# A change to a kernel

A Trainium2 kernel in raw Bass. Each change is traced through the code before it is run; then its result is given, and at the end why.

## The inputs

The reference program's inputs, by name, type and shape:

~~~text
L0_attn_in_features: float32 [2, 2048, 256]
L0_attn_q_proj_weight: float32 [256, 256]
L0_attn_k_proj_weight: float32 [256, 256]
L0_attn_v_proj_weight: float32 [256, 256]
L0_attn_o_proj_weight: float32 [256, 256]
L0_ffn_router_DE: float32 [256, 8]
L0_ffn_w_in_shared_FD: float32 [512, 256]
L0_ffn_w_out_shared_DF: float32 [256, 512]
L0_ffn_w_swiglu_FD: float32 [512, 256]
L0_ffn_w_in_eDF: float32 [8, 256, 512]
L0_ffn_w_swiglu_eDF: float32 [8, 256, 512]
L0_ffn_w_out_eFD: float32 [8, 512, 256]
L1_attn_W: float32 [512, 256]
L1_ffn_W1: float32 [1024, 256]
L1_ffn_b1: float32 [1024]
L1_ffn_W2: float32 [256, 1024]
L1_ffn_b2: float32 [256]
~~~

## The kernel

This version passes the check below. Parts that the changes do not touch are left out, as marked.

~~~python
from contextlib import ExitStack, contextmanager
import concourse.bass as bass
from concourse import mybir
F32 = mybir.dt.float32
F32R = mybir.dt.float32r
BF16 = mybir.dt.bfloat16
I32 = mybir.dt.int32
ALU = mybir.AluOpType
ACT = mybir.ActivationFunctionType
AX = mybir.AxisListType
P = 128
BATCH, SEQ, D = 2, 2048, 256
TOK = BATCH * SEQ
DC = D // P
TILES = TOK // P
TB = 4
BT = TB * P
BLOCKS = TOK // BT
HEADS, DH = 16, D // 16
HG = 4
GROUPS = HEADS // HG
# ... lines 22 to 27 left out
EXPERTS, TOP_K, FF = 8, 2, 512
FC = FF // P
D_FF = 4 * D
# ... lines 31 to 37 stand in the diff
    return handle
def sems(k, stem, names):
    return [sem(k, f"{stem}_{n}") for n in names.split()]
# ... lines 41 to 47 left out
            def _(pool):
                for handle in k["used"]:
                    pool.sem_clear(handle)
def wait_past(eng, sem, value):
    if not isinstance(value, int) or value > 0:
        eng.wait_ge(sem, value)
def hold(eng, k, sem, value):
    eng.wait_ge(sem, value)
    eng.sem_inc(k["passed"], 1)
def is_first(i):
    return isinstance(i, int) and i == 0
def is_last(i, count):
    return isinstance(i, int) and i == count - 1
def at_least(value):
    return max(value, 0) if isinstance(value, int) else value
def over_blocks(eng, count, body):
    for j in range(2):
        body(j, j, 0)
    if count > 4:
        with eng.Fori(1, count // 2 - 1) as n:
            for j in range(2):
                body(2 * n + j, j, n)
    for j in range(2):
        body(count - 2 + j, j, count // 2 - 1)
# ... lines 72 to 97 left out
def phase_constants(k):
    nc = k["nc"]
    made, picked = sems(k, "constants", "made picked")
    with nc.Block() as block:
        @block.gpsimd
        def _(pool):
# ... lines 104 to 109 left out
            pool.affine_select(out=k["causal"][:, :], in_=k["causal"][:, :], compare_op=ALU.is_ge, fill=-3.0e38,
                               base=0, pattern=[[-1, P]], channel_multiplier=1).then_inc(picked, 1)
            pool.affine_select(out=k["ident"][:, :], in_=k["ident"][:, :], compare_op=ALU.not_equal, fill=1.0,
                               base=0, pattern=[[-1, P]], channel_multiplier=1).then_inc(picked, 1)
            pool.affine_select(out=k["head_sel"][:, :], in_=k["head_sel"][:, :], compare_op=ALU.is_ge, fill=0.0,
                               base=0, pattern=[[-DH, P // DH]], channel_multiplier=1).then_inc(picked, 1)
            pool.wait_ge(picked, 3)
            pool.affine_select(out=k["head_sel"][:, :], in_=k["head_sel"][:, :], compare_op=ALU.is_ge, fill=0.0,
                               base=DH - 1, pattern=[[DH, P // DH]], channel_multiplier=-1).then_inc(picked, 1)
# ... lines 119 to 140 left out
        last = dve.tensor_scalar(out(t), w["X"][:, bass.ds(first + TB * b + t, 1), :], w["moments"][:, j, t, 0:1],
                                 w["rstd"][:, j, t:t + 1], ALU.subtract, ALU.mult)
    last.then_inc(w["xn_ok"], 1)
def phase_qkv(k):
    nc, io = k["nc"], k["io"]
    with ExitStack() as mem:
        def sb(name, shape, dt):
            return mem.enter_context(nc.sbuf_tensor(name, shape, dt))
        def ps(name, shape, dt=F32):
            return mem.enter_context(nc.psum_tensor(name, shape, dt))
# ... lines 151 to 153 left out
        xn = sb("xn1", [P, 2, TB, D], F32)
# ... lines 155 to 164 left out
        over = sb("over", [1, 2, 8], F32)
        zeros = sb("shift_zeros", [P, HEADS * TOK * 3 // P], BF16)
# ... lines 167 to 208 left out
            def _(pool):
                pool.memset(zeros[:, :].bitcast(I32), 0).then_inc(zero_ok, 1)
                pool.wait_ge(zero_ok, 1)
                pool.memset(k["first_stacks"][1][SHIFT_ROWS:P], 1.0).then_inc(zero_ok, 1)
                pool.wait_ge(zero_ok, 2)
                def body(i, j, n):
                    pool.wait_ge(part2_ok, i + 1)
                    wait_past(pool, parts_out[j], 48 * n)
                    pool.tensor_tensor(part3[:, j], rest[:, j], part2[:, j], ALU.subtract).then_inc(part3_ok, 1)
                over_blocks(pool, BLOCKS, body)
# ... lines 219 to 352 left out
    for slots, dst, m in ((Q_SLOTS, Q, 0), (K_SLOTS, K, 1)):
# ... lines 354 to 356 left out
def phase_shift(k):
    nc, io = k["nc"], k["io"]
    QT = SEQ // P
    with ExitStack() as mem:
        def sb(name, shape, dt):
            return mem.enter_context(nc.sbuf_tensor(name, shape, dt))
# ... lines 363 to 378 left out
            def _(sp):
                with where_unsafe(sp):
                    load_stacks(sp, io, 0, 0, Q[:, :, :], K[:, :, :], loaded)
                    with sp.Fori(0, GROUPS - 1) as g:
                        for b in range(BATCH):
                            hold(sp, k, scores_ok, EACH * (BATCH * g + b + 1))
                            load_stacks(sp, io, g + b, 1 - b, Q[:, :, :], K[:, :, :], loaded)
                    sp.wait_ge(scores_ok, EACH * (UNITS - 1))
                    load_stacks(sp, io, GROUPS - 1, 1, Q[:, :, :], K[:, :, :], loaded)
                    sp.wait_ge(loaded, 16 * 12 * UNITS)
# ... lines 389 to 449 left out
def phase_attention(k):
    nc, io = k["nc"], k["io"]
# ... lines 452 to 459 left out
    with ExitStack() as mem:
        def sb(name, shape, dt):
            return mem.enter_context(nc.sbuf_tensor(name, shape, dt))
# ... lines 463 to 472 left out
        ones_ok, zero_ok, v_ok, scores_ok, exp_ok, mask_ok, pv_ok, sums_ok, turned_ok, inv_ok, result_ok = sems(
            k, "attention", "ones_ok zero_ok v_ok scores_ok exp_ok mask_ok pv_ok sums_ok turned_ok inv_ok result_ok")
# ... lines 475 to 478 left out
            def load(eng, u, g, j):
                load_stacks(eng, io, g, j, Q[j], K[j], loaded[j])
                load_shifts(eng, u, j)
# ... lines 482 to 485 left out
                def store(u, j, n):
                    for q in range(SLICES):
                        hold(sp, k, result_ok, SLICES * u + q + 1 + 2)
                        to = io["attended"].rearrange("g b (s t p) c -> (g b) s p t c", p=P, t=TB)
                        sp.dma_start(to[bass.ds(u, 1), q].rearrange("o p t c -> p (o t) c"),
                                     result[:, q % 2].rearrange("p t h d -> p t (h d)")).then_inc(stored[q % 2], 16)
# ... lines 492 to 502 left out
            def _(pool):
                pool.memset(K[1][SHIFT_ROWS:P], 1.0).then_inc(ones_ok, 1)
                pool.wait_ge(ones_ok, 1)
                with pool.Fori(0, UNITS // 2) as n:
                    for j in range(2):
                        u = 2 * n + j
                        for g in DIAG:
                            off = TILE_LIST[g][2]
                            block_of = probs[:, g % PROB_BUFS, :, off:off + P]
                            hold(pool, k, exp_ok, 2 * NT * u + 2 * g + 2 + 2)
                            pool.affine_select(out=block_of, in_=block_of, compare_op=ALU.is_ge, fill=0.0, base=0,
                                               pattern=[[0, HG], [1, P]], channel_multiplier=-1).then_inc(mask_ok, 1)
            @block.scalar
            def _(act):
                act.sem_inc(exp_ok, 2)
                with act.Fori(0, UNITS // 2) as n:
                    for j in range(2):
                        u = 2 * n + j
                        for g, (q, t, off) in enumerate(TILE_LIST):
                            for p in range(2):
                                s = 2 * g + p
                                if p == 0:
                                    act.wait_ge(pv_ok, NT * u + g + 1)
                                act.wait_ge(scores_ok, 2 * NT * u + s + 1)
                                act.activation(probs[:, g % PROB_BUFS, 2 * p:2 * p + 2, off:BT],
                                               ps_s[:, s % SCORE_BUFS, :, off:BT], ACT.Exp).then_inc(exp_ok, 1)
# ... lines 529 to 620 left out
def phase_tokens(k):
    nc, io = k["nc"], k["io"]
    FULL = [P, TB, EXPERTS, EXPERTS]
    RANKS, PLACES, CHOSEN = 12, 6, 7
    with ExitStack() as mem:
        def sb(name, shape, dt):
            return mem.enter_context(nc.sbuf_tensor(name, shape, dt))
        def ps(name, shape, dt=F32):
            return mem.enter_context(nc.psum_tensor(name, shape, dt))
# ... lines 630 to 633 left out
        rows = sb("attended_rows", [P, 2, TB, GROUPS, HG * DH], F32)
        aT_hi, aT_lo = sb("aT_hi", [P, DC, BT], F32R), sb("aT_lo", [P, DC, BT], F32R)
        xn = sb("xn2", [P, 2, TB, D], F32)
# ... lines 637 to 645 left out
        before = sb("before", [P, P], BF16)
        ones = sb("ones_square", [P, P], BF16)
        region_int = sb("region_int", [P, EXPERTS], I32)
        region = sb("region", [P, EXPERTS], F32)
        base = sb("next_row", [P, EXPERTS], F32)
        place = sb("place", [P, TB, EXPERTS], F32)
        picked = sb("picked", [P, TOP_K, TB, EXPERTS], F32)
# ... lines 653 to 665 stand in the diff
        tile_row = sb("tile_row_f", [1, SLOT_TILES], F32)
        end_row = sb("end_row", [1, EXPERTS], I32)
        wi_hi, wi_lo = sb("w_in_hi", [P, DC, FF], F32R), sb("w_in_lo", [P, DC, FF], F32R)
        wg_hi, wg_lo = sb("w_swiglu_hi", [P, DC, FF], F32R), sb("w_swiglu_lo", [P, DC, FF], F32R)
        wo_hi, wo_lo = sb("w_out_hi", [P, FC, D], F32R), sb("w_out_lo", [P, FC, D], F32R)
# ... lines 671 to 684 stand in the diff
        ps_b = ps("ps_places", [P, TB + 1, EXPERTS])
        norm = layer_norm(k, mem, "ln2")
# ... lines 687 to 694 stand in the diff
        mid_ok, gated_ok, silu_ok, h_ok, hi_ok, lo_ok, s_ok, s_used = sems(
            k, "shared", "mid_ok gated_ok silu_ok h_ok hi_ok lo_ok s_ok s_used")
        with nc.Block() as block:
            @block.sync
            def _(sp):
                def load(i):
                    b, t0 = i * BT // SEQ, i * BT % SEQ
                    for g in range(GROUPS):
                        sp.dma_start(rows[:, i % 2, :, g, :],
                                     io["attended"][g, b, t0:t0 + BT, :].rearrange("(t p) c -> p t c", p=P)
                                     ).then_inc(rows_in[i % 2], 16)
                sp.dma_start(w_raw[:, :, :], io["wo"].rearrange("(c p) n -> p c n", p=P)).then_inc(w_in, 16)
                load(0)
                sp.dma_start(r_raw[:, :, :], io["router"].rearrange("(c p) n -> p c n", p=P)).then_inc(w_in, 16)
# ... lines 709 to 721 stand in the diff
                                             ).then_inc(k["experts_in"], 16)
                sp.wait_ge(pad_ok, 1)
                for e in range(EXPERTS):
                    at = sp.value_load(end_row[0:1, e:e + 1], min_val=e * REGION, max_val=e * REGION + TOK)
                    sp.dma_start(io["slots_in"][bass.ds(at, P), :], zeros[:, :]).then_inc(pads_out, 16)
                sp.wait_ge(spare_ok, 16)
                sp.wait_ge(pads_out, 16 * EXPERTS)
            @block.gpsimd
            def _(pool):
                pool.memset(zeros[:, :], 0.0).then_inc(made, 1)
                pool.memset(lower[:, :, :], 1.0).then_inc(made, 1)
                pool.memset(higher[:, :, :], 1.0).then_inc(made, 1)
                pool.memset(before[:, :], 1.0).then_inc(made, 1)
                pool.memset(ones[:, :], 1.0).then_inc(made, 1)
# ... lines 736 to 742 stand in the diff
                                   pattern=[[-1, EXPERTS], [1, EXPERTS]], channel_multiplier=0).then_inc(made, 1)
                pool.affine_select(out=before[:, :], in_=before[:, :], compare_op=ALU.is_gt, fill=0.0, base=0,
                                   pattern=[[1, P]], channel_multiplier=-1).then_inc(made, 1)
                def low(b, f):
                    pool.wait_ge(hi_ok, FC * b + f + 1)
                    pool.tensor_tensor(h_lo[:, f], h[:, f % 2], h_hi[:, f].bitcast(F32), ALU.subtract
                                       ).then_inc(lo_ok, 1)
                def scatter(b, s):
                    r, t = s % TOP_K, s // TOP_K
                    pool.wait_ge(scaled_ok, TOP_K * TB * b + s + 1)
                    pool.indirect_dma_start(
                        out=io["slots_in"],
                        out_offset=bass.IndirectOffsetOnAxis(ap=k["slot"][:, r, TB * b + t:TB * b + t + 1], axis=0),
                        in_=scaled[:, s, :], in_offset=None).then_inc(scattered, 16)
                for b in range(BLOCKS + 1):
                    left = list(range(TOP_K * TB)) if b else []
                    if b:
                        pool.wait_ge(place_step, PLACES * b)
# ... lines 761 to 767 left out
                pool.wait_ge(scattered, 16 * TOP_K * TILES)
            @block.scalar
            def _(act):
                def gates(b):
                    act.wait_ge(rank_step, RANKS * b + RANKS)
                    wait_past(act, scaled_ok, at_least(TOP_K * TB * b))
                    act.activation(gate[:, :, :], score_of[:, :, :], ACT.Sigmoid).then_inc(gate_ok, 1)
# ... lines 775 to 798 left out
            def _(dve):
# ... lines 800 to 806 left out
                def rank_block(b):
                    local = 0
                    def link(op):
                        nonlocal local
                        local += 1
                        op.then_inc(rank_step, 1)
                        dve.wait_ge(rank_step, RANKS * b + local)
# ... lines 814 to 829 left out
                def chosen_scores(b):
                    local = CHOSEN
                    def link(op):
                        nonlocal local
                        local += 1
                        op.then_inc(rank_step, 1)
                        dve.wait_ge(rank_step, RANKS * b + local)
# ... lines 837 to 840 left out
                    wait_past(dve, gate_ok, b)
                    link(dve.tensor_reduce(score_of[:, :, :], picked[:, :, :, :], AX.X, ALU.add))
                    assert local == RANKS
                def place_block(b):
                    local = 0
                    def link(op):
                        nonlocal local
                        local += 1
                        op.then_inc(place_step, 1)
                        dve.wait_ge(place_step, PLACES * b + local)
                    dve.wait_ge(counted, b + 1)
                    link(dve.tensor_tensor(place[:, :, :], ps_b[:, 0:TB, :],
                                           base[:, :].unsqueeze(1).to_broadcast([P, TB, EXPERTS]), ALU.add))
                    link(dve.tensor_tensor(base[:, :], base[:, :], ps_b[:, TB, :], ALU.add))
                    for r in range(TOP_K):
                        link(dve.tensor_tensor(picked[:, r], is_rank[:, r], place[:, :, :], ALU.mult))
                    link(dve.tensor_reduce(place_of[:, :, :], picked[:, :, :, :], AX.X, ALU.add))
                    link(dve.tensor_copy(k["slot"][:, :, bass.ds(TB * b, TB)], place_of[:, :, :]))
                    assert local == PLACES
# ... lines 860 to 868 stand in the diff
                    nonlocal table
                    table += 1
                    op.then_inc(table_step, 1)
                    dve.wait_ge(table_step, table)
                def make_tables():
                    dve.tensor_copy(end_row[:, :], base[0:1, :]).then_inc(pad_ok, 1)
                    link(dve.tensor_tensor(count[:, :], base[:, :], region[:, :], ALU.subtract))
                    link(dve.tensor_scalar(padded[:, :], count[:, :], float(P - 1), None, ALU.add))
# ... lines 877 to 892 stand in the diff
                    link(dve.tensor_tensor(passed_end[:, :, :], tile_start[:, :].unsqueeze(2).to_broadcast(table_shape),
                                           ends[0:1, :].unsqueeze(1).to_broadcast(table_shape), ALU.is_ge))
                    link(dve.tensor_reduce(expert[:, :], passed_end[:, :, :], AX.X, ALU.add))
                    link(dve.tensor_scalar(k["tile_expert"][:, :], expert[:, :], float(EXPERTS - 1), None, ALU.min))
                    link(dve.tensor_tensor(skipped[:, :, :], passed_end[:, :, :],
                                           unused[0:1, :].unsqueeze(1).to_broadcast(table_shape), ALU.mult))
                    link(dve.tensor_reduce(tile_row[:, :], skipped[:, :, :], AX.X, ALU.add))
                    link(dve.tensor_tensor(tile_row[:, :], tile_row[:, :], tile_start[:, :], ALU.add))
                    link(dve.tensor_scalar(k["tile_place"][:, :], tile_row[:, :], 1.0 / P, None, ALU.mult))
                def step(i, j, n):
# ... lines 903 to 919 left out
                    if live(i - 1):
                        for f in range(FC):
# ... lines 922 to 925 left out
                            dve.tensor_tensor(h[:, f % 2], silu[:, f % 2], ps_g[:, :], ALU.mult).then_inc(h_ok, 1)
# ... lines 927 to 933 left out
                    if isinstance(i, int) and i == 0:
                        for n, (raw, hi, lo) in enumerate(zip(s_raws, (wi_hi, wg_hi, wo_hi), (wi_lo, wg_lo, wo_lo))):
                            dve.wait_ge(s_high, n + 1)
                            dve.tensor_tensor(lo[:, :, :], raw, hi[:, :, :].bitcast(F32), ALU.subtract
                                              ).then_inc(s_split, 1)
                dve.sem_inc(s_used, 2)
                dve.wait_ge(w_in, 32)
# ... lines 941 to 947 stand in the diff
                over_steps(dve, step)
            @block.tensor
            def _(pe):
                def turn_a(i, j, n):
                    pe.wait_ge(rows_in[j], 16 * GROUPS * (n + 1))
                    wait_past(pe, x_turn["lo_ok"], at_least(DC * (i - 1)))
                    turn_block(pe, a_turn, i, lambda t, c: rows[:, j, t, 2 * c:2 * c + 2, :].rearrange("p g c -> p (g c)"))
# ... lines 955 to 970 left out
                def scores(i, j):
                    pe.wait_ge(x_turn["lo_ok"], DC * i + DC)
                    wait_past(pe, rank_step, at_least(RANKS * (i - 1) + 2))
# ... lines 974 to 1010 left out
                def step(i, j, n):
# ... lines 1012 to 1019 left out
                    if live(i - 1):
                        scores(i - 1, 1 - j)
                        if isinstance(i, int) and i == 1:
                            pe.wait_ge(s_split, 3)
# ... lines 1024 to 1029 left out
def phase_experts(k):
    nc, io = k["nc"], k["io"]
    with ExitStack() as mem:
        def sb(name, shape, dt):
            return mem.enter_context(nc.sbuf_tensor(name, shape, dt))
        def ps(name, shape, dt=F32):
            return mem.enter_context(nc.psum_tensor(name, shape, dt))
# ... lines 1037 to 1043 stand in the diff
        hT = sb("slot_hT", [P, FC, P], F32)
        y = sb("slot_y", [P, 2, D], F32)
        ps_x, ps_h, ps_y = ps("ps_xT", [P, DC, P]), ps("ps_hT", [P, FC, P]), ps("ps_slot_y", [P, D])
        ps_m, ps_g = ps("ps_slot_mid", [P, 2, FF]), ps("ps_slot_gated", [P, 2, FF])
        w_in = sem(k, "experts_w_in")
# ... lines 1049 to 1055 stand in the diff
                if (n % 3 == 2) == own:
                    eng.wait_ge(w_high, n + 1)
                    eng.tensor_tensor(lo, lo.bitcast(F32), hi.bitcast(F32), ALU.subtract).then_inc(w_low, 1)
        with nc.Block() as block:
            @block.sync
            def _(sp):
                src = io["slots_in"].rearrange("(s p) d -> s p d", p=P)
                def load(i, j):
                    at = sp.value_load(k["tile_place"][0:1, bass.ds(i, 1)], min_val=0, max_val=SLOTS // P - 1)
                    sp.dma_start(rows[:, j, :], src[bass.ds(at, 1)].rearrange("o p d -> p (o d)")
                                 ).then_inc(rows_in[j], 16)
                load(0, 0)
                load(1, 1)
                for e in range(EXPERTS):
# ... lines 1070 to 1087 stand in the diff
            def _(act):
                def turned(i, j):
                    act.wait_ge(x_ok, i + 1)
                    wait_past(act, gated_ok, i)
                    act.activation(xT_hi[:, :, :], ps_x[:, :, :], ACT.Copy).then_inc(x_high, 1)
                def result(i, j, n):
                    act.wait_ge(yps_ok, i + 1)
                    wait_past(act, y_out[j], 16 * n)
                    act.activation(y[:, j], ps_y[:, :], ACT.Copy).then_inc(y_ok, 1)
                def body(i, j, n):
                    act.wait_ge(mid_ok, i + 1)
                    wait_past(act, h_ok, i)
                    act.activation(silu[:, :], ps_m[:, j], ACT.Silu).then_inc(silu_ok, 1)
                    if not is_last(i, SLOT_TILES):
                        turned(i + 1, 1 - j)
                    if not is_first(i):
                        result(i - 1, 1 - j, n - (1 - j))
                act.wait_ge(k["experts_in"], 16 * 2 * EXPERTS)
                for hi, lo in halves:
                    act.activation(hi, lo.bitcast(F32), ACT.Copy).then_inc(w_high, 1)
# ... lines 1108 to 1111 left out
            def _(dve):
# ... lines 1113 to 1116 left out
                def x_rest(i, j):
                    dve.wait_ge(x_high, i + 1)
                    dve.tensor_tensor(xT_lo[:, :, :], ps_x[:, :, :], xT_hi[:, :, :].bitcast(F32), ALU.subtract).then_inc(x_low, 1)
                def body(i, j, n):
                    if not is_first(i):
                        turned(i - 1, 1 - j)
                    dve.wait_ge(silu_ok, i + 1)
                    dve.wait_ge(gated_ok, i + 1)
                    dve.tensor_tensor(h[:, :], silu[:, :], ps_g[:, j], ALU.mult).then_inc(h_ok, 1)
                    if not is_last(i, SLOT_TILES):
                        x_rest(i + 1, 1 - j)
# ... lines 1128 to 1132 left out
            def _(pe):
# ... lines 1134 to 1163 left out
                def body(i, j, n):
                    e = expert_of(i)
                    pe.wait_ge(x_low, i + 1)
                    wait_past(pe, h_ok, at_least(i - 1))
                    expand(i, j, e, ps_m, wi_hi, wi_lo, mid_ok)
                    if not is_first(i):
                        turn_h(i - 1, 1 - j)
                    expand(i, j, e, ps_g, wg_hi, wg_lo, gated_ok)
                    if not is_last(i, SLOT_TILES):
                        turn_x(i + 1, 1 - j, n + j)
                    if not is_first(i):
                        contract(i - 1, 1 - j)
# ... lines 1176 to 1180 left out
SEQ_TILES = SEQ // P
SEQ_BLOCKS = SEQ // BT
def phase_keys(k, b):
    nc, io = k["nc"], k["io"]
    with ExitStack() as mem:
        def sb(name, shape, dt):
            return mem.enter_context(nc.sbuf_tensor(name + str(b), shape, dt))
        def ps(name, shape, dt=F32):
            return mem.enter_context(nc.psum_tensor(name + str(b), shape, dt))
        w_raw = sb("kv_raw", [P, DC, 2 * D], F32)
        w_hi, w_lo = sb("kv_hi", [P, DC, 2 * D], F32R), sb("kv_lo", [P, DC, 2 * D], F32R)
        back = None if b else sb("back", [P, 2, TOP_K, TB, D], F32)
        xn = sb("xn3", [P, SEQ_BLOCKS, TB, D], F32)
        ps_t, ps_k, ps_v = ps("ps_x3", [P, DC, BT]), ps("ps_k3", [P, DC, BT]), ps("ps_v3", [P, TB, D])
        if b:
            size, gamma = sb("abs_sum", [P, 2], F32), sb("gamma", [P, 2], F32)
# ... lines 1197 to 1201 left out
        w_in, w_split, sum_ok, k_ok, k_hi, k_lo, v_ok, v_hi, v_lo = sems(
            k, f"keys{b}", "w_in w_split sum_ok k_ok k_hi k_lo v_ok v_hi v_lo")
        back_in = [sems(k, f"back_in{b}_{n}", "even odd") for n in range(TOP_K)]
        mlp_in, size_ok, summed, ones_ok, gamma_ok = sems(k, f"ternary{b}", "mlp_in size_ok summed ones_ok gamma_ok")
        T0 = b * SEQ_TILES
        def v_rest(eng, i):
            for g in range(2):
                eng.wait_ge(v_hi, 2 * i + g + 1)
                t = TB * i + 2 * g
                full = v_raw[:, g] if b else ps_v[:, 2 * g:2 * g + 2, :]
                eng.tensor_tensor(k["v_lo"][:, t:t + 2, :], full, k["v_hi"][:, t:t + 2, :].bitcast(F32), ALU.subtract).then_inc(v_lo, 1)
# ... lines 1213 to 1219 stand in the diff
            @block.gpsimd
            def _(pool):
                def residual(i):
                    x = k["X"][:, T0 + TB * i:T0 + TB * i + TB, :]
                    pool.wait_ge(norm["xn_ok"], i + 1)
                    pool.tensor_tensor(x, x, xn[:, i], ALU.add).then_inc(k["residual_ok"], 1)
# ... lines 1226 to 1247 stand in the diff
                    high_parts(act, x_turn, i, lambda c: k["qT_hi"][:, c, i * BT:(i + 1) * BT])
                norm_root(act, norm, 0, 0)
                q_high(0)
                norm_root(act, norm, 1, 1)
                for i in range(SEQ_BLOCKS):
# ... lines 1253 to 1269 left out
                if b:
                    act.wait_ge(mlp_in, 32)
                    for m in range(2):
                        if m:
                            act.wait_ge(size_ok, m)
                        act.activation(absolute[:, :], k["mlp_raw"][m].rearrange("p c n -> p (c n)"), ACT.Abs,
                                       accum_out=size[:, m:m + 1]).then_inc(size_ok, 1)
            @block.vector
            def _(dve):
                def normed(i):
                    j = i % 2
# ... lines 1281 to 1287 stand in the diff
                    norm_apply(dve, norm, i, j, lambda t: xn[:, i, t:t + 1, :], T0)
                def split():
# ... lines 1290 to 1301 left out
                for i in range(SEQ_BLOCKS):
                    at = slice(i * BT, (i + 1) * BT)
                    for c in range(DC):
                        dve.wait_ge(k_hi, DC * i + c + 1)
                        dve.tensor_tensor(k["kT_lo"][:, c, at], ps_k[:, c], k["kT_hi"][:, c, at].bitcast(F32),
                                          ALU.subtract).then_inc(k_lo, 1)
# ... lines 1308 to 1313 left out
                if b:
                    dve.wait_ge(summed, 1)
                    dve.tensor_scalar(gamma[:, :], ps_g[:, :], 1.0 / (D * D_FF), EPS, ALU.mult, ALU.add).then_inc(gamma_ok, 1)
                    dve.wait_ge(gamma_ok, 1)
                    for n, sign in enumerate((0.5, -0.5)):
                        dve.tensor_scalar(k["half_gamma"][:, n, :], gamma[:, :], sign, None, ALU.mult).then_inc(gamma_ok, 1)
            @block.tensor
            def _(pe):
# ... lines 1322 to 1345 left out
                if b:
                    pe.wait_ge(ones_ok, 1)
                    pe.wait_ge(size_ok, 2)
                    pe.matmul(ps_g[:, :], ones[:, :], size[:, :], start=True, stop=True).then_inc(summed, 1)
CUTS = SEQ_TILES // 4
CUT = D * D_FF // P // CUTS
def phase_attend(k, b):
    nc, io = k["nc"], k["io"]
    with ExitStack() as mem:
        def sb(name, shape, dt):
            return mem.enter_context(nc.sbuf_tensor(name + str(b), shape, dt))
        def ps(name, shape, dt=F32):
            return mem.enter_context(nc.psum_tensor(name + str(b), shape, dt))
# ... lines 1359 to 1366 left out
        back = None if b else sb("next_back", [P, TOP_K, SEQ_TILES, D], F32)
        ps_s, ps_t, ps_o = ps("ps_s3", [P, SEQ]), ps("ps_p3", [P, 2, TB, P]), ps("ps_o3", [P, 2, BT])
        s_ok, masked_ok, chunk_ok, top_ok, neg_ok, exp_ok = sems(
            k, f"attend{b}", "s_ok masked_ok chunk_ok top_ok neg_ok exp_ok")
        t_ok, hi_ok, lo_ok, pv_ok, total_ok, inv_ok, used_ok = sems(
# ... lines 1372 to 1375 left out
        back_in = [] if b else sems(k, "next_rows_in", "first second third fourth")
        T0 = b * SEQ_TILES
        PARTS = [(q, g, min(TB, q + 1 - g)) for q in range(SEQ_TILES) for g in range(0, q + 1, TB)]
# ... lines 1379 to 1405 stand in the diff
                    m, at = n // 2 // CUTS, n // 2 % CUTS * CUT
                    raw = k["mlp_raw"][m].rearrange("p c n -> p (c n)")[:, at:at + CUT]
# ... lines 1408 to 1416 left out
                def soften(q):
                    for n in OF[q]:
                        _, g, m = PARTS[n]
                        dve.wait_ge(s_ok, n + 1)
                        if n == OF[q][-1]:
                            diag = ps_s[:, q * P:(q + 1) * P]
                            dve.tensor_tensor(diag, diag, k["causal"][:, :], ALU.add).then_inc(masked_ok, 1)
# ... lines 1424 to 1426 left out
                    dve.wait_ge(chunk_ok, OF[q][-1] + 1)
                    dve.tensor_reduce(top[:, q:q + 1], chunk_top[:, q, 0:len(OF[q])], AX.X, ALU.max).then_inc(top_ok, 1)
                    dve.wait_ge(top_ok, q + 1)
                    dve.tensor_scalar(neg_top[:, q:q + 1], top[:, q:q + 1], -1.0, None, ALU.mult).then_inc(neg_ok, 1)
                def lows(n):
                    dve.wait_ge(hi_ok, n + 1)
                    m = PARTS[n][2]
                    dve.tensor_tensor(pT_lo[:, n % 2, 0:m], ps_t[:, n % 2, 0:m], pT_hi[:, n % 2, 0:m].bitcast(F32),
                                      ALU.subtract).then_inc(lo_ok, 1)
# ... lines 1436 to 1456 left out
            def _(act):
# ... lines 1458 to 1466 left out
                def high(n):
# ... lines 1468 to 1523 left out
def phase_mlp(k):
    nc, io = k["nc"], k["io"]
    FC4 = D_FF // P
    with ExitStack() as mem:
        def sb(name, shape, dt):
            return mem.enter_context(nc.sbuf_tensor(name, shape, dt))
        def ps(name, shape, dt=F32):
            return mem.enter_context(nc.psum_tensor(name, shape, dt))
# ... lines 1532 to 1534 left out
        xn = sb("xn4", [P, 2, TB, D], F32)
# ... lines 1536 to 1544 left out
        y_out = sems(k, "y_out", "even odd")
        with nc.Block() as block:
            @block.sync
            def _(sp):
                sp.dma_start(b1[:, :], io["b1"]).then_inc(b_in, 16)
                sp.dma_start(b2[:, :], io["b2"].to_broadcast([P, D])).then_inc(b_in, 16)
                out = io["out"].rearrange("(n p) d -> p n d", p=P)
                for i in range(BLOCKS):
                    sp.wait_ge(y_ok, 2 * i + 2)
                    sp.dma_start(out[:, TB * i:TB * i + TB, :], y[:, i % 2]).then_inc(y_out[i % 2], 16)
                for j in range(2):
                    sp.wait_ge(y_out[j], 16 * (BLOCKS // 2))
            @block.gpsimd
            def _(pool):
                def body(i, j, n):
                    for f in range(FC4):
                        at = FC4 * i + f
                        pool.wait_ge(h_ok, at + 1)
                        pool.tensor_tensor(h_lo[:, j, f], h[:, f % 2], h_hi[:, j, f].bitcast(F32), ALU.subtract
                                           ).then_inc(lo_ok, 1)
                over_blocks(pool, BLOCKS, body)
            @block.scalar
            def _(act):
# ... lines 1568 to 1570 left out
                def body(i, j, n):
                    if not is_last(i, BLOCKS):
                        norm_root(act, norm, i + 1, 1 - j)
                    wait_past(act, yps_ok, at_least(2 * (i - 1)))
                    for f in range(FC4):
                        act.wait_ge(hps_ok, FC4 * i + f + 1)
                        act.activation(h_hi[:, j, f], ps_h[:, f % 3], ACT.Relu, bias=b1[:, f:f + 1]).then_inc(hi_ok, 1)
                        if f == 6 and not is_last(i, BLOCKS):
                            high_parts(act, x_turn, i + 1, lambda c: xT_hi[:, 1 - j, c])
                over_blocks(act, BLOCKS, body)
            @block.vector
            def _(dve):
# ... lines 1583 to 1593 left out
                def body(i, j, n):
# ... lines 1595 to 1620 left out
            def _(pe):
# ... lines 1622 to 1636 left out
                def body(i, j, n):
# ... lines 1638 to 1653 left out
def program(nc, io):
    io = dict(io)
    def scratch(name, shape, dt):
        return nc.dram_tensor(name, shape, dt, kind="Internal").ap()
# ... lines 1658 to 1665 stand in the diff
        k["X"] = ctx.enter_context(nc.sbuf_tensor("X", [P, TILES, D], F32))
        k["ident"] = ctx.enter_context(nc.sbuf_tensor("ident", [P, P], F32))
        k["causal"] = ctx.enter_context(nc.sbuf_tensor("causal", [P, P], F32))
        k["head_sel"] = ctx.enter_context(nc.sbuf_tensor("head_sel", [P, P // DH], BF16))
# ... lines 1670 to 1676 stand in the diff
            k["V"] = mem.enter_context(nc.sbuf_tensor("V", [P, GROUPS, TILES, HG, DH + 1], F32))
            k["first_stacks"] = [mem.enter_context(nc.sbuf_tensor(name, [P, HG, SEQ], BF16)) for name in ("Q_even", "K_even")]
            k["loaded"] = sems(k, "unit_loaded", "even odd")
# ... lines 1680 to 1683 left out
        with ExitStack() as mem, semaphores(k):
            k["we_in"] = mem.enter_context(nc.sbuf_tensor("we_in", [P, EXPERTS, DC, FF], F32R))
            k["we_swiglu"] = mem.enter_context(nc.sbuf_tensor("we_swiglu", [P, EXPERTS, DC, FF], F32R))
# ... lines 1687 to 1689 left out
        k["mlp_ternary"] = [ctx.enter_context(nc.sbuf_tensor("w1_ternary", [P, DC, D_FF], F32R))[:, :, :],
                            ctx.enter_context(nc.sbuf_tensor("w2_ternary", [P, D_FF // P, D], F32R))[:, :, :]]
        with semaphores(k):
            for b in range(BATCH):
              with ExitStack() as mem:
                  def sb(name, shape, dt=F32R):
                      return mem.enter_context(nc.sbuf_tensor(name + str(b), shape, dt))
# ... lines 1697 to 1725 left out
    io = {name: nc.dram_tensor(name, a.shape, mybir.dt.from_np(a.dtype), kind="ExternalInput").ap()
          for name, a in arrays.items()}
# ... lines 1728 to 1731 left out
~~~

## The check

Each version is built for the chip and then run in the instruction-level simulator with its race detector on. The run must end, and the outputs must be finite and agree with the reference within bounds. A version can fail by a data race, a semaphore race, a deadlock, NaN or inf, wrong values, a read of memory that it has not written, or a refusal by the build. The simulator fills memory that was never written with NaN and refuses most reads of bytes that still belong to an earlier tile.

## Change 1, to the kernel above

~~~diff
--- before.py
+++ after.py
@@ -31,7 +31,7 @@
 SLOT_TILES = TOP_K * TOK // P + EXPERTS
 REGION = TOK + P
 SLOTS = EXPERTS * REGION + EXPERTS * P
-OUT_SLOTS = SLOT_TILES * P
+ROW = D + 1
 def sem(k, name):
     handle = k["sem_ctx"].enter_context(k["nc"].semaphore(name))
     k["used"].append(handle)
@@ -653,13 +653,15 @@
         place_of = sb("place_of", [P, TOP_K, TB], F32)
         score_of = sb("score_of", [P, TOP_K, TB], F32)
         gate = sb("gate", [P, TOP_K, TB], F32)
-        scaled = sb("scaled_rows", [P, TOP_K * TB, D], F32)
+        scaled = sb("scaled_rows", [P, TOP_K * TB, ROW], F32)
+        home_int = sb("home_row_int", [P, TB, TOP_K], I32)
+        spare_int = sb("spare_row_int", [P, 1], I32)
         count = sb("count", [P, EXPERTS], F32)
         padded = sb("padded_int", [P, EXPERTS], I32)
         room = sb("room", [P, EXPERTS], F32)
         ends = sb("ends", [P, EXPERTS], F32)
         unused = sb("unused_rows", [P, EXPERTS], F32)
-        zeros = sb("zero_row", [P, D], F32)
+        zeros = sb("zero_row", [P, ROW], F32)
         start_int = sb("tile_start_int", [1, SLOT_TILES], I32)
         tile_start = sb("tile_start", [1, SLOT_TILES], F32)
         expert = sb("tile_expert_f", [1, SLOT_TILES], F32)
@@ -671,14 +673,10 @@
         silu = sb("silu", [P, 2, BT], F32)
         h = sb("h_shared", [P, 2, BT], F32)
         w_raw = silu[:, 0, :].rearrange("p (c n) -> p c n", c=DC)
-        s_raws = (h[:, :, :], scaled[:, 0:4, :].rearrange("p s d -> p (s d)").rearrange("p (c n) -> p c n", c=DC),
-                  scaled[:, 4:8, :])
-        moved, out_row, moved_sum = (silu[:, :, :].rearrange("p n t -> p (n t)")[:, at:at + size] for at, size in (
-            (0, TOP_K * TILES * (EXPERTS - 1)), (512, TOP_K * TILES), (512 + TOP_K * TILES, TOP_K * TILES)))
-        moved = moved.rearrange("p (s e) -> p s e", e=EXPERTS - 1)
         passed_end, skipped = (a[0:1, :, :].rearrange("p n t -> p (n t)")[:, 0:SLOT_TILES * EXPERTS].rearrange(
             "p (s e) -> p s e", e=EXPERTS) for a in (silu, h))
         h_hi, h_lo = sb("h_hi", [P, FC, BT], F32R), sb("h_lo", [P, FC, BT], F32R)
+        s_raws = (h[:, :, :], k["we_swiglu"][:, EXPERTS - 1].bitcast(F32), xn[:, 1])
         ps_t, ps_y = ps("ps_turned", [P, DC, BT]), ps("ps_rows", [P, TB, D])
         ps_m, ps_g = ps("ps_mid", [P, BT]), ps("ps_gated", [P, BT])
         ps_r = ps("ps_router", [P, TB, 2, EXPERTS])
@@ -687,8 +685,8 @@
         a_turn, x_turn = turner(k, "a_turn", ps_t), turner(k, "x2_turn", ps_t)
         w_in, w_split, y_ok, added_ok, r_ok, r_used = sems(k, "out_projection", "w_in w_split y_ok added_ok r_ok r_used")
         rows_in = sems(k, "rows_in", "even odd")
-        made, rank_step, chosen_ok, counted, place_step, gate_ok, scaled_ok = sems(
-            k, "route", "made rank_step chosen_ok counted place_step gate_ok scaled_ok")
+        made, tagged, rank_step, counted, place_step, gate_ok, scaled_ok = sems(
+            k, "route", "made tagged rank_step counted place_step gate_ok scaled_ok")
         table_step, spare_ok, pad_ok, pads_out = sems(k, "table", "table_step spare_ok pad_ok pads_out")
         scattered = sem(k, "scattered")
         s_in, s_high, s_split = sems(k, "shared", "w_in w_high w_split")
@@ -709,13 +707,14 @@
                 load(1)
                 for name, raw in zip(("w_in_shared", "w_swiglu", "w_out_shared"), s_raws):
                     sp.dma_start(raw, io[name].rearrange("(c p) n -> p c n", p=P)).then_inc(s_in, 16)
-                sp.wait_ge(made, 1)
+                sp.wait_ge(tagged, 1)
                 sp.dma_start(io["slots_in"][EXPERTS * REGION:SLOTS, :].rearrange("(n p) d -> p n d", p=P),
-                             zeros[:, :].unsqueeze(1).to_broadcast([P, EXPERTS, D])).then_inc(spare_ok, 16)
+                             zeros[:, :].unsqueeze(1).to_broadcast([P, EXPERTS, ROW])).then_inc(spare_ok, 16)
                 for i in range(2, BLOCKS):
                     sp.wait_ge(a_turn["ps_ok"], i - 1)
                     load(i)
                     if i == 3:
+                        sp.wait_ge(s_split, 3)
                         for name, w in (("w_in_e", k["we_in"]), ("w_swiglu_e", k["we_swiglu"])):
                             for e in range(EXPERTS):
                                 sp.dma_start(w[:, e].bitcast(F32), io[name][e].rearrange("(c p) f -> p c f", p=P)
@@ -736,7 +735,10 @@
                 pool.iota(region_int[:, :], pattern=[[REGION, EXPERTS]], base=0, channel_multiplier=0).then_inc(made, 1)
                 pool.iota(start_int[:, :], pattern=[[P, SLOT_TILES]], base=0,
                           channel_multiplier=0).then_inc(made, 1)
-                pool.wait_ge(made, 7)
+                pool.iota(home_int[:, :, :], pattern=[[P, TB], [TOK, TOP_K]], base=-BT, channel_multiplier=1
+                          ).then_inc(made, 1)
+                pool.iota(spare_int[:, :], pattern=[[0, 1]], base=TOP_K * TOK, channel_multiplier=1).then_inc(made, 1)
+                pool.wait_ge(made, 9)
                 pool.affine_select(out=lower[:, :, :], in_=lower[:, :, :], compare_op=ALU.is_gt, fill=0.0, base=0,
                                    pattern=[[1, EXPERTS], [-1, EXPERTS]], channel_multiplier=0).then_inc(made, 1)
                 pool.affine_select(out=higher[:, :, :], in_=higher[:, :, :], compare_op=ALU.is_ge, fill=0.0, base=0,
@@ -860,9 +862,12 @@
                 def scale_rows(b, j):
                     dve.wait_ge(gate_ok, b + 1)
                     wait_past(dve, scattered, 16 * TOP_K * TB * b)
+                    dve.wait_ge(tagged, b + 2)
+                    homes = scaled[:, :, D:ROW]
+                    dve.tensor_scalar(homes, homes, float(BT), None, ALU.add).then_inc(tagged, 1)
                     for s in range(TOP_K * TB):
                         r, t = s % TOP_K, s // TOP_K
-                        dve.tensor_scalar(scaled[:, s, :], xn[:, j, t, :], gate[:, r, t:t + 1], None,
+                        dve.tensor_scalar(scaled[:, s, 0:D], xn[:, j, t, :], gate[:, r, t:t + 1], None,
                                           ALU.mult).then_inc(scaled_ok, 1)
                 table = 0
                 def link(op):
@@ -877,16 +882,6 @@
                     link(dve.tensor_scalar(padded[:, :], padded[:, :], -P, None, ALU.bitwise_and))
                     link(dve.tensor_copy(room[:, :], padded[:, :]))
                     link(dve.tensor_scalar(unused[:, :], room[:, :], -1.0, float(REGION), ALU.mult, ALU.add))
-                    slots = k["slot"][:, :, :].rearrange("p r t -> p (r t)")
-                    slot_shape = [P, TOP_K * TILES, EXPERTS - 1]
-                    link(dve.tensor_copy(out_row[:, :], slots))
-                    link(dve.tensor_tensor(moved[:, :, :], out_row[:, :].unsqueeze(2).to_broadcast(slot_shape),
-                                           region[:, 1:EXPERTS].unsqueeze(1).to_broadcast(slot_shape), ALU.is_ge))
-                    link(dve.tensor_tensor(moved[:, :, :], moved[:, :, :],
-                                           unused[:, 0:EXPERTS - 1].unsqueeze(1).to_broadcast(slot_shape), ALU.mult))
-                    link(dve.tensor_reduce(moved_sum[:, :], moved[:, :, :], AX.X, ALU.add))
-                    link(dve.tensor_tensor(out_row[:, :], out_row[:, :], moved_sum[:, :], ALU.subtract))
-                    link(dve.tensor_copy(k["out_slot"][:, :, :].rearrange("p r t -> p (r t)"), out_row[:, :]))
                     link(dve.tensor_tensor_scan(ends[:, :], room[:, :], zeros[:, 0:EXPERTS], 0.0, ALU.add, ALU.add))
                     dve.wait_ge(lo_ok, FC * BLOCKS)
                     table_shape = [1, SLOT_TILES, EXPERTS]
@@ -941,7 +936,10 @@
                 split_weights(dve, w_raw[:, :, :], w_hi[:, :, :], w_lo[:, :, :], w_split, 0)
                 split_weights(dve, r_raw[:, :, :], router[:, :, 0, :], router[:, :, 1, :], w_split, 2)
                 a_low(0)
-                dve.wait_ge(made, 10)
+                dve.wait_ge(made, 12)
+                dve.tensor_copy(zeros[:, D:ROW], spare_int[:, :]).then_inc(tagged, 1)
+                dve.tensor_copy(scaled[:, :, D:ROW], home_int[:, :, :].rearrange("p t r -> p (t r)").unsqueeze(2)
+                                ).then_inc(tagged, 1)
                 dve.tensor_copy(region[:, :], region_int[:, :])
                 dve.tensor_copy(base[:, :], region_int[:, :])
                 link(dve.tensor_copy(tile_start[:, :], start_int[:, :]))
@@ -1037,7 +1035,8 @@
         wi_lo, wg_lo = k["we_in"], k["we_swiglu"]
         wi_hi, wg_hi = sb("we_in_hi", [P, EXPERTS, DC, FF], F32R), sb("we_swiglu_hi", [P, EXPERTS, DC, FF], F32R)
         wo = sb("we_out", [P, EXPERTS, FC, D], F32)
-        rows = sb("slot_rows", [P, 2, D], F32)
+        rows = sb("slot_rows", [P, 2, ROW], F32)
+        home = sb("home_row", [P, 2, 1], I32)
         xT_hi, xT_lo = sb("slot_xT_hi", [P, DC, P], F32R), sb("slot_xT_lo", [P, DC, P], F32R)
         silu = sb("slot_silu", [P, FF], F32)
         h = sb("slot_h", [P, FF], F32)
@@ -1049,7 +1048,7 @@
         rows_in, y_out = sems(k, "slot_rows_in", "even odd"), sems(k, "slot_y_out", "even odd")
         x_ok, x_high, x_low, mid_ok, gated_ok, silu_ok, h_ok, hps_ok, hT_ok, yps_ok, y_ok = sems(
             k, "slot", "x_ok x_high x_low mid_ok gated_ok silu_ok h_ok hps_ok hT_ok yps_ok y_ok")
-        w_high, w_low = sems(k, "experts_split", "high low")
+        w_high, w_low, home_ok = sems(k, "experts", "w_high w_low home_ok")
         halves = [(hi[:, e], lo[:, e]) for e in range(EXPERTS) for hi, lo in ((wi_hi, wi_lo), (wg_hi, wg_lo))]
         def low_weights(eng, own):
             for n, (hi, lo) in enumerate(halves):
@@ -1070,18 +1069,26 @@
                     sp.dma_start(wo[:, e], io["w_out_e"][e].rearrange("(c p) f -> p c f", p=P)).then_inc(w_in, 16)
                 with sp.Fori(0, SLOT_TILES // 2 - 1) as n:
                     for j in range(2):
+                        hold(sp, k, home_ok, 2 * n + j + 1)
                         hold(sp, k, x_ok, 2 * n + j + 1)
                         load(2 * n + j + 2, j)
             @block.gpsimd
             def _(pool):
                 low_weights(pool, True)
-                dst = io["slots_out"].rearrange("(s p) d -> s p d", p=P)
-                def store(i, j, n):
+                def find_home(i, j, n):
+                    hold(pool, k, rows_in[j], 16 * n + 16)
+                    pool.tensor_copy(home[:, j], rows[:, j, D:ROW]).then_inc(home_ok, 1)
+                def body(i, j, n):
+                    if not is_first(i):
+                        hold(pool, k, y_out[1 - j], 16 * (n + j))
+                    if not is_last(i, SLOT_TILES):
+                        find_home(i + 1, 1 - j, n + j)
+                    hold(pool, k, home_ok, i + 1)
                     hold(pool, k, y_ok, i + 1)
-                    pool.dma_start(dst[bass.ds(i, 1)].rearrange("o p d -> p (o d)"), y[:, j, :]).then_inc(y_out[j], 16)
-                with pool.Fori(0, SLOT_TILES // 2) as n:
-                    for j in range(2):
-                        store(2 * n + j, j, n)
+                    pool.indirect_dma_start(out=io["routed"], out_offset=bass.IndirectOffsetOnAxis(ap=home[:, j], axis=0),
+                                            in_=y[:, j, :], in_offset=None).then_inc(y_out[j], 16)
+                find_home(0, 0, 0)
+                over_blocks(pool, SLOT_TILES, body)
                 for j in range(2):
                     pool.wait_ge(y_out[j], 16 * (SLOT_TILES // 2))
             @block.scalar
@@ -1213,7 +1220,18 @@
         with nc.Block() as block:
             @block.sync
             def _(sp):
+                def load(i):
+                    for r in range(TOP_K):
+                        sp.dma_start(back[:, i % 2, r], io["routed"][TOK * r:TOK * r + TOK, :].rearrange(
+                            "(n p) d -> p n d", p=P)[:, T0 + TB * i:T0 + TB * i + TB, :]).then_inc(back_in[r][i % 2], 16)
+                if not b:
+                    load(0)
                 sp.dma_start(w_raw[:, :, :], io["w_kv"].rearrange("(c p) n -> p c n", p=P)).then_inc(w_in, 16)
+                if not b:
+                    load(1)
+                    for i in range(2, SEQ_BLOCKS):
+                        sp.wait_ge(sum_ok, 2 * i - 2)
+                        load(i)
                 if b:
                     for m, name in enumerate(("w1", "w2")):
                         sp.dma_start(k["mlp_raw"][m], io[name].rearrange("(c p) n -> p c n", p=P)).then_inc(mlp_in, 16)
@@ -1226,22 +1244,9 @@
                 if b:
                     pool.memset(ones[:, :], 1.0).then_inc(ones_ok, 1)
                 for i in range(SEQ_BLOCKS):
+                    residual(i)
                     if b:
-                        residual(i)
                         v_rest(pool, i)
-                        continue
-                    if i >= 2:
-                        pool.wait_ge(sum_ok, 2 * i - 2)
-                    for r in range(TOP_K):
-                        for t in range(TB):
-                            T = T0 + TB * i + t
-                            pool.indirect_dma_start(
-                                out=back[:, i % 2, r, t, :], out_offset=None, in_=io["slots_out"],
-                                in_offset=bass.IndirectOffsetOnAxis(ap=k["out_slot"][:, r, T:T + 1], axis=0)
-                            ).then_inc(back_in[r][i % 2], 16)
-                if not b:
-                    for i in range(SEQ_BLOCKS):
-                        residual(i)
             @block.scalar
             def _(act):
                 def q_high(i):
@@ -1281,7 +1286,7 @@
                     x = k["X"][:, T0 + TB * i:T0 + TB * i + TB, :]
                     if not b:
                         for r in range(TOP_K):
-                            dve.wait_ge(back_in[r][j], 16 * TB * (i // 2 + 1))
+                            dve.wait_ge(back_in[r][j], 16 * (i // 2 + 1))
                             dve.tensor_tensor(x, x, back[:, j, r], ALU.add).then_inc(sum_ok, 1)
                             dve.wait_ge(sum_ok, 2 * i + r + 1)
                     norm_measure(dve, norm, i, j, T0)
@@ -1379,27 +1384,24 @@
         OF = [[n for n, part in enumerate(PARTS) if part[0] == q] for q in range(SEQ_TILES)]
         with nc.Block() as block:
             if not b:
+                @block.sync
+                def _(sp):
+                    for i in range(SEQ_BLOCKS):
+                        sp.wait_ge(pv_ok, OF[TB * i // 2][-1] + 1)
+                        for r in range(TOP_K):
+                            at = T0 + SEQ_TILES + TB * i
+                            sp.dma_start(back[:, r, TB * i:TB * i + TB, :], io["routed"][TOK * r:TOK * r + TOK, :].rearrange(
+                                "(n p) d -> p n d", p=P)[:, at:at + TB, :]).then_inc(back_in[i], 16)
                 @block.gpsimd
                 def _(pool):
-                    def gather(t):
-                        for r in range(TOP_K):
-                            T = T0 + SEQ_TILES + t
-                            pool.indirect_dma_start(
-                                out=back[:, r, t, :], out_offset=None, in_=io["slots_out"],
-                                in_offset=bass.IndirectOffsetOnAxis(ap=k["out_slot"][:, r, T:T + 1], axis=0)
-                            ).then_inc(back_in[t // TB], 16)
                     def add(i):
-                        pool.wait_ge(back_in[i], 16 * TOP_K * TB)
+                        pool.wait_ge(back_in[i], 16 * TOP_K)
                         x = k["X"][:, T0 + SEQ_TILES + TB * i:T0 + SEQ_TILES + TB * i + TB, :]
                         for r in range(TOP_K):
                             pool.tensor_tensor(x, x, back[:, r, TB * i:TB * i + TB, :], ALU.add).then_inc(summed, 1)
                             pool.wait_ge(summed, TOP_K * i + r + 1)
-                    for t in range(SEQ_TILES):
-                        pool.wait_ge(pv_ok, OF[min(t, SEQ_TILES - TB)][-1] + 1)
-                        gather(t)
-                        if t > TB and t % TB == 1:
-                            add(t // TB - 1)
-                    add(SEQ_BLOCKS - 1)
+                    for i in range(SEQ_BLOCKS):
+                        add(i)
             @block.vector
             def _(dve):
                 def ternary(n):
@@ -1658,8 +1660,8 @@
     io["qk"] = scratch("qk_parts", (3, BATCH, 2, GROUPS, HG * DH, SEQ), BF16)
     io["shift"] = scratch("shift_parts", (3, GROUPS, BATCH, HG, SEQ), BF16)
     io["attended"] = scratch("attended", (GROUPS, BATCH, SEQ, HG * DH), F32)
-    io["slots_in"] = scratch("slots_in", (SLOTS, D), F32)
-    io["slots_out"] = scratch("slots_out", (OUT_SLOTS, D), F32)
+    io["slots_in"] = scratch("slots_in", (SLOTS, ROW), F32)
+    io["routed"] = scratch("routed_rows", (TOP_K * TOK + P, D), F32)
     with ExitStack() as ctx:
         k = {"nc": nc, "io": io}
         k["passed"], k["residual_ok"] = (ctx.enter_context(nc.semaphore(name)) for name in ("passed", "residual_ok"))
@@ -1670,7 +1672,6 @@
         k["eps"] = ctx.enter_context(nc.sbuf_tensor("eps", [P, 1], F32))
         k["unsafe"] = ctx.enter_context(nc.sbuf_tensor("unsafe", [1, 1], I32))
         k["slot"] = ctx.enter_context(nc.sbuf_tensor("slot", [P, TOP_K, TILES], I32))
-        k["out_slot"] = ctx.enter_context(nc.sbuf_tensor("out_slot", [P, TOP_K, TILES], I32))
         k["tile_expert"] = ctx.enter_context(nc.sbuf_tensor("tile_expert", [1, SLOT_TILES], I32))
         k["tile_place"] = ctx.enter_context(nc.sbuf_tensor("tile_place", [1, SLOT_TILES], I32))
         with ExitStack() as mem, semaphores(k):
~~~

### Trace

1. Hunks in order.
 - `OUT_SLOTS` goes and `ROW = D + 1` = 257 comes.
 - `scaled` and `zeros` widen to ROW; `home_int`, `spare_int` are new; `moved`, `out_row`, `moved_sum` go.
 - `s_raws` moves from `scaled` to `we_swiglu[:, 7]` and `xn[:, 1]`.
 - Semaphore `tagged` replaces `chosen_ok`.
 - SP waits on `tagged` before the spare store, and on `s_split` before the expert loads.
 - Two iotas raise `made` from 7 to 9 and from 10 to 12.
 - `scale_rows` updates column D of `scaled`; the `out_slot` table goes.
 - `phase_experts` gets wider `rows`, `home`, `home_ok`, a scatter into `routed`.
 - `phase_keys` and `phase_attend` load `routed` with plain SP DMAs.
 - DRAM tensors `slots_in` (ROW wide) and `routed` (8320 rows) are declared.

2. Are the `made` counts right? Five memsets, two old iotas and two new ones make 9; three affine selects make 12. DVE waits for 12 before copying `spare_int` and `home_int`, so both iotas and the `zeros` memset are complete. The new waits match.

3. Does column D hold the right row? `home_int[p,t,r]` = -512 + 128t + 4096r + p. Flattened `(t r)`, entry s has r = s % 2, t = s // 2, which is the decomposition in `scale_rows`. Block 0 adds 512: 128t + 4096r + p. Block 3 has had 2048 added: 1536 + 128t + 4096r + p. Block 7 ends at token 4095, r = 1: row 8191. All are exact in fp32. Copy operands are [P,8,1] on both sides.

4. Is the in-place update ordered? `tagged` is 1 after the `zeros` copy, 2 after the initial copy, and b+2 before block b's update. `dve.wait_ge(tagged, b + 2)` therefore covers the read after write that VectorE's queue alone would not make safe, as the Trainium skill's VectorE page warns. The earlier block's scatters read the column; `wait_past(dve, scattered, 128 b)` counts all of them, eight per block at 16.
 A scatter waits on `scaled_ok` for a later DVE instruction than the update. The PSUM page gives VectorE a strict FIFO queue, and `last.then_inc(w["xn_ok"], 1)` publishes a group of DVE writes by its last instruction in the same manner. The scatter sees the updated column.

5. Could SP's `wait_ge(tagged, 1)` read half-made `zeros`? The first increment is the `zeros[:, D:ROW]` copy itself, and DVE had waited for the memset. No later write to `zeros` is printed. Before that copy DVE needs `w_in`, weight splits and `a_low(0)`; their loads, `w_raw`, `r_raw` and `load(0)`, are issued by SP before its wait. No cycle forms.

6. Do the new staging places collide? Shapes: `we_swiglu[:, 7]` is [P,2,512], `xn[:, 1]` is [P,4,256]; both match the rearranged weights. The expert load of e = 7 now follows `sp.wait_ge(s_split, 3)`; each split on DVE follows `s_high`, so both ACT's read and DVE's read are over. The staging DMAs are earlier on SP, so that wait can be met.
 For `xn[:, 1]`, the splits stand in the `i == 0` step of DVE. The first normalised write to parity 1 belongs to block 1; its call stands in left-out lines 903 to 919. Within printed lines the splits end step 0, so a block 1 write in step 1 is issued after them; a wait that covers their reads is not among the printed lines. Nothing printed puts it sooner.

7. Pad rows: `zeros` row p carries 8192 + p, up to 8319, the last row of `routed`. A tile's pad rows are consecutive rows of one store, hence distinct, and a spare tile holds all 128. No index repeats within a scatter, the case the Trainium skill's DMA page warns about. Different tiles do repeat spare rows, so the scatters have to be ordered.

8. Pool loop in `phase_experts`, 72 tiles. Prologue: `find_home(0,0,0)` waits `rows_in[0]` 16.
 - i = 0: `find_home(1,1,0)` waits `rows_in[1]` 16; then `home_ok` 1, `y_ok` 1, scatter.
 - i = 1: `y_out[0]` 16; `find_home(2,0,1)` waits `rows_in[0]` 32; scatter.
 - i = 20 (n = 10, j = 0): `y_out[1]` 160 = ten odd scatters, 19 included; `find_home(21,1,10)` waits 176.
 - i = 71: `y_out[0]` 16·36 = 576; no `find_home`.
 Each scatter is complete before the next is issued, which orders the repeated spare rows. Overwriting `home[:, 1 - j]` follows scatter i-1, its last reader. The indirect DMA reads `home[:, j]` after `home_ok` i+1.

9. Is `rows` protected? SP reloads slot j for tile 2n+j+2 after both `home_ok` and `x_ok` reach 2n+j+1, so Pool's and PE's reads of that tile are done. The last trip, n = 34, loads 70 and 71. Each `rows_in[j]` has one DMA in flight.

10. Does the new dependence close a cycle? Load i+2 needs home i, which needs scatter i-2, hence result i-2. PE issues `contract(i-2)` in body i-1 after `turn_x(i)`, which needs load i, not i+2. Load i needs home i-2 and result i-4. Loads 2 and 3 need homes 0 and 1, which need no result. ACT's result for tile i waits for scatter i-2. The chain always goes back in time.

11. Operands: Pool's copy is SBUF to SBUF, fp32 to I32; offset AP is [P,1]; `y[:, j]` is [P,256], as wide as `routed`. PE's own slices of `rows` are left out; widening adds a column beyond 0 to 255.

12. `phase_keys`, b = 0: `back[:, i % 2, r]` and the sliced DRAM view are [P,4,256]. Loads 0 and 1 are free; load 2 waits `sum_ok` 2 (block 0, both r), load 3 waits 4. DVE waits `back_in` 16, 16, 32, 32, one DMA per count. The gather's factor TB was removed from the wait too. `residual(i)` depends on `xn_ok` only, so taking it earlier blocks nobody.

13. `phase_attend`: `back_in[i]` gets two DMAs of 16, and `add(i)` waits for 32, the full count. `at` is 16, 20, 24, 28, ending at tile 32. SP paces on PE's `pv_ok` at q = 0, 2, 4, 6; no printed PE wait depends on these loads. `routed` rows were all scattered and awaited with `y_out[j]` 576 before.

14. Names: `chosen_ok`, `out_slot`, `slots_out` and `OUT_SLOTS` have no remaining printed use; left-out lines cannot be checked. With `moved`, `out_row` and `moved_sum` gone, the tables reuse `silu` only after the `lo_ok` wait. Space changes by under 1 KiB per partition in `phase_tokens`.

15. No fault was reached. The riskiest new access is the repeated write of `routed` spare rows by successive scatters; `hold(pool, k, y_out[1 - j], 16 * (n + j))` closes it. The residual doubt is the unseen time of the first write to `xn[:, 1]`. The forecast is a pass.

Verdict before the run: it passes the check (chance of passing: 82 in 100).

### Result

The version passed the check. It also gave the right result on a Trainium2 chip.

## Why change 1 passed

A near version failed with a data race:

~~~text
RaceCondition: Single-core race (core 0)
WRITE(routed_rows) without proper synchronization with prior op WRITE(routed_rows) that updates slot_y_out_even to 576, but this WRITE only waited on slot_y_out_even >= 560. Both are SDMA packets (numbered per (queue, engine) ring, over the whole run, in the order their producers registered them): prior is packet #134 on SWDGE queue 0 (qPoolDynamic) engine 0; current is packet #135 on SWDGE queue 0 (qPoolDynamic) engine 0: same ring (engine 0), but no packet from #134 up to (not including) #135 carries DMB or WB, and a bit on the later packet itself orders nothing before it. Remedy: DMB or WB  [cut]
[cut]
~~~

From that version to this one:

~~~diff
--- before.py
+++ after.py
@@ -1070,5 +1070,5 @@
                 with sp.Fori(0, SLOT_TILES // 2 - 1) as n:
                     for j in range(2):
-                        sp.wait_ge(home_ok, 2 * n + j + 1)
+                        hold(sp, k, home_ok, 2 * n + j + 1)
                         hold(sp, k, x_ok, 2 * n + j + 1)
                         load(2 * n + j + 2, j)
@@ -1077,11 +1077,12 @@
                 low_weights(pool, True)
                 def find_home(i, j, n):
-                    pool.wait_ge(rows_in[j], 16 * n + 16)
-                    wait_past(pool, y_out[j], 16 * n)
+                    hold(pool, k, rows_in[j], 16 * n + 16)
                     pool.tensor_copy(home[:, j], rows[:, j, D:ROW]).then_inc(home_ok, 1)
                 def body(i, j, n):
+                    if not is_first(i):
+                        hold(pool, k, y_out[1 - j], 16 * (n + j))
                     if not is_last(i, SLOT_TILES):
                         find_home(i + 1, 1 - j, n + j)
-                    pool.wait_ge(home_ok, i + 1)
+                    hold(pool, k, home_ok, i + 1)
                     hold(pool, k, y_ok, i + 1)
                     pool.indirect_dma_start(out=io["routed"], out_offset=bass.IndirectOffsetOnAxis(ap=home[:, j], axis=0),
~~~

The easiest place to break is the ordering of Pool's 72 scatters into `routed`. Pad rows and spare tiles carry indices 8192 to 8319, so different tiles can name the same rows, and the Trainium skill's DMA page states that two DMAs through one engine or queue are not ordered; in this kernel the wait on the completion semaphore orders them.

The line that keeps it right is `hold(pool, k, y_out[1 - j], 16 * (n + j))`, placed outside the `is_last` guard. At i = 71 (j = 1, n = 35) it waits for `y_out[0]` at 16·36 = 576, which is scatter 70.

In the near version the same count sat inside `find_home`: `wait_past(pool, y_out[j], 16 * n)`, called with `1 - j, n + j`. `find_home` runs only `if not is_last(i, SLOT_TILES)`, so body 71 never made that wait. The last even wait before scatter 71 was body 69's: n = 34, j = 1, giving 16·35 = 560. The message says exactly this: the prior write takes `slot_y_out_even` to 576, the current one had waited only for 560. So the pair is scatters 70 and 71. The message does not name rows; that both tiles wrote spare rows is likely.

No printed load reads rows 8192 and up, so harm from a spare-row overlap on a chip is doubtful; no chip run of the near version is shown.

The trace in hindsight. The forecast was right. Step 8 decided it: it ran i = 71 by hand and found the wait of 576 although `find_home` is skipped there, the one trip where the near version fails. Recounted: i = 20 waits 160, ten odd scatters, and `made` is 9 then 12.

Step 6 rested on left-out lines for the first write to `xn[:, 1]`, and step 4 closed the column's visibility partly by likeness to `last.then_inc(w["xn_ok"], 1)`. The simulator pass settles the first within its race rules; the second is consistent with both runs.

To carry over. When DMAs from one queue may write the same DRAM rows, check that each issue waits for the previous one's full completion count, and run the last trip by hand, where a wait tucked into a skipped prefetch helper disappears.
